# A change to a kernel

A Trainium2 kernel in raw Bass. Each change is traced through the code before it is run; then its result is given, and at the end why.

## The inputs

The reference program's inputs, by name, type and shape:

~~~text
L0_attn_x: float32 [4, 1024, 256]
L0_attn_Wz_f: float32 [256, 256]
L0_attn_bz_f: float32 [256]
L0_attn_Wh_f: float32 [256, 256]
L0_attn_bh_f: float32 [256]
L0_attn_Wz_b: float32 [256, 256]
L0_attn_bz_b: float32 [256]
L0_attn_Wh_b: float32 [256, 256]
L0_attn_bh_b: float32 [256]
L0_attn_W_out: float32 [512, 256]
L0_attn_b_out: float32 [256]
L0_ffn_wf: float32 [256, 256]
L0_ffn_uf: float32 [256, 256]
L0_ffn_bf: float32 [256]
L0_ffn_wi: float32 [256, 256]
L0_ffn_ui: float32 [256, 256]
L0_ffn_bi: float32 [256]
L0_ffn_wc: float32 [256, 256]
L0_ffn_uc: float32 [256, 256]
L0_ffn_bc: float32 [256]
L0_ffn_wo: float32 [256, 256]
L0_ffn_uo: float32 [256, 256]
L0_ffn_bo: float32 [256]
L0_ffn_in_c: float32 [256]
L0_c: float32 [4, 256]
L0_wmod: float32 [256, 1536]
L1_attn_Wq: float32 [256, 256]
L1_attn_Wk: float32 [256, 256]
L1_attn_Wv: float32 [256, 256]
L1_attn_lq1: float32 [8]
L1_attn_lq2: float32 [8]
L1_attn_lk1: float32 [8]
L1_attn_lk2: float32 [8]
L1_attn_Wo: float32 [256, 256]
L1_attn_bo: float32 [256]
L1_attn_ln1_g: float32 [256]
L1_attn_ln1_b: float32 [256]
L1_attn_ln2_g: float32 [256]
L1_attn_ln2_b: float32 [256]
L1_attn_W1: float32 [1024, 256]
L1_attn_b1: float32 [1024]
L1_attn_W2: float32 [256, 1024]
L1_attn_b2: float32 [256]
L1_ffn_w_red: float32 [256, 16]
L1_ffn_wg: float32 [8, 16]
L1_ffn_W1: float32 [8, 256, 512]
L1_ffn_b1: float32 [8, 512]
L1_ffn_W2: float32 [8, 512, 256]
L1_ffn_b2: float32 [8, 256]
L1_c: float32 [4, 256]
L1_wmod: float32 [256, 1536]
~~~

## The kernel

This version passes the check below. Parts that the changes do not touch are left out, as marked.

~~~python
from contextlib import ExitStack
import numpy as np
import concourse.bass as bass
from concourse import mybir
F32 = mybir.dt.float32
U32 = mybir.dt.uint32
I32 = mybir.dt.int32
ALU = mybir.AluOpType
ACT = mybir.ActivationFunctionType
AX = mybir.AxisListType
P = 128
B, S, DM = 4, 1024, 256
# ... lines 13 to 18 left out
EPS = 1e-5
LAMBDA_INIT = 0.8 - 0.6 * float(np.exp(-0.3 * 1.0))
# ... lines 21 to 30 left out
class Steps:
    def __init__(self, eng, sem, base=0):
        self.eng, self.sem, self.base, self.n = eng, sem, base, 0
    def did(self, ins):
        ins.then_inc(self.sem, 1)
        self.n += 1
        return self.base + self.n
    def then(self, ins):
        self.eng.wait_ge(self.sem, self.did(ins))
class Core:
# ... lines 41 to 46 left out
    def hold(self, eng, sem, value):
        eng.wait_ge(sem, value)
        eng.sem_inc(self.passed, 1)
    def sem(self, name):
        return self.ctx.enter_context(self.nc.semaphore(name))
# ... lines 52 to 56 left out
def gru_stats(c, dve, order, b):
    for t in range(TB):
        last = order.did(dve.bn_stats(c.gru_stats[:, t, :], x_tile(c, b, t)))
    c.hold(dve, order.sem, last)
# ... lines 61 to 63 left out
def gru_normalize(c, dve, b):
    dve.wait_ge(c.gru_rstd_ready, b + 1)
    for t in range(TB):
        last = dve.tensor_scalar(c.gru_xhat[:, t, :], x_tile(c, b, t), c.gru_mv[:, t, 0:1], c.gru_rs[:, t:t + 1],
                                 ALU.subtract, ALU.mult)
        if t % TJ == TJ - 1:
            last.then_inc(c.gru_xhat_ready, 1)
def gru_rstd(c, pool, b):
    c.hold(pool, c.gru_stats_ready, b + 1)
    pool.tensor_scalar(c.gru_ve[:], c.gru_mv[:, :, 1], EPS, None, ALU.add).then_inc(c.gru_pool_order, 1)
    pool.wait_ge(c.gru_pool_order, b + 1)
    pool.tensor_tensor(c.gru_rs[:], c.gru_ve[:], c.mhalf[:, 0:TB], ALU.pow).then_inc(c.gru_rstd_ready, 1)
def x_tile(c, b, t):
    return c.X[:, b * TJ + (t // TJ * TH + t % TJ), :]
def setup(c):
    nc, d = c.nc, c.d
    c.X = c.sb("X", [P, TILES, DM])
# ... lines 81 to 84 left out
    c.mhalf = c.sb("mhalf", [P, P])
# ... lines 86 to 101 left out
    with ExitStack() as own:
# ... lines 103 to 112 left out
        rows_stored, dve_order, ident_clear = c.sem("rows_stored"), c.sem("dve_order0"), c.sem("ident_clear")
        with nc.Block() as block:
            def load_x(eng, b, sem):
                for h in range(HALVES):
                    at = h * TH + b * TJ
                    eng.dma_start(c.X[:, at:at + TJ, :], d["x"][b, h * TJ * P:(h + 1) * TJ * P, :].rearrange(
                        "(t p) n -> p t n", p=P)).then_inc(sem, 16)
            @block.sync
            def _(sp):
# ... lines 122 to 128 left out
                sp.dma_start(c.wo[:, 4, :], r.broadcast_to([P, DM])).then_inc(c.gru_w_loaded, 16)
# ... lines 130 to 135 left out
                sp.dma_start(c.rows0[:], rows_dram[:, 0:2, :].unsqueeze(0).broadcast_to([P, B, 2, DM])
                             ).then_inc(c.rows_loaded, 16)
                sp.dma_start(c.rows1[:], rows_dram[:, 2:8, :].unsqueeze(0).broadcast_to([P, B, 6, DM])
                             ).then_inc(c.rows_loaded, 16)
            @block.gpsimd
            def _(pool):
                pool.memset(c.ones[:], 1.0)
                pool.memset(c.mhalf[:], -0.5)
# ... lines 144 to 171 left out
            def clamp_gate(dve, order, gate):
                order.then(dve.tensor_scalar(mag[:], gate, -1.0, None, ALU.mult))
                order.did(dve.scalar_tensor_tensor(mag[:], gate, 0.25, mag[:], ALU.max, ALU.max))
                order.then(dve.tensor_scalar(sgn[:], gate, 0.0, 2.0, ALU.is_ge, ALU.mult))
                order.then(dve.scalar_tensor_tensor(gate, sgn[:], 1.0, mag[:], ALU.subtract, ALU.mult)
                           )
            @block.vector
            def _(dve):
                order = Steps(dve, dve_order)
# ... lines 181 to 184 left out
                for q, name in enumerate(("bz_f", "bz_b")):
                    dve.tensor_scalar(c.nbz[:, q, :], c.cols[:, COL[name]:COL[name] + KD], -1.0, None, ALU.mult)
                dve.wait_ge(colp_ready, 1)
                for n, (l, j) in enumerate(COL_PARTS):
                    dve.tensor_scalar(c.modT[l][:, j * KD:(j + 1) * KD, :], colp[:, n], float(j in (1, 4)), None, ALU.add)
                for n in range(4):
                    dve.wait_ge(rowp_ready, n + 1)
                    order.then(dve.tensor_copy(rows[:, 2 * n:2 * n + 2, :],
# ... lines 193 to 195 left out
                for j in (3, 6):
                    dve.tensor_scalar(rows[:, j, :], rows[:, j, :], 1.0, None, ALU.add).then_inc(rows_ready, 1)
                clamp_gate(dve, order, rows[:, 4:8:3, :])
                dve.wait_ge(dve_order, order.n)
                dve.sem_inc(rows_ready, 1)
def gru(c):
    nc, d = c.nc, c.d
    c.phase = "gru_"
    with ExitStack() as own:
# ... lines 205 to 219 left out
        dve_order = c.sem("gru_dve_order")
# ... lines 221 to 224 left out
        with nc.Block() as block:
            @block.gpsimd
            def _(pool):
                pool.wait_ge(c.gru_w_loaded, 48)
                pool.wait_ge(c.rows_loaded, 32)
                def do_row(b, more):
# ... lines 231 to 234 left out
                    pool.tensor_tensor(wo_b[:], wo[:], ga.broadcast_to([P, 5, DM]), ALU.mult).then_inc(wo_ready, 1)
                batch_rows(pool, do_row)
            @block.scalar
            def _(act):
                def by_feature(b):
                    for n in range(4):
                        k, q = n // 2, n % 2
                        c.hold(act, tp_ready, b * 4 + n + 1)
# ... lines 243 to 309 left out
            def _(dve):
# ... lines 311 to 313 left out
                def do_row(b, more):
                    order = Steps(dve, dve_order, b * 16)
                    for u in range(4):
                        s = u % 2
                        dve.wait_ge(gates_ready, 4 + b * 16 + u * 4 + 4)
                        order.then(dve.scalar_tensor_tensor(SG[:, s, :], SG[:, s, :], 0.5, R[:, s, :], ALU.min, ALU.add))
                        order.then(dve.tensor_tensor(SG[:, s, :], SG[:, s, :], Z[:, s, :], ALU.mult))
# ... lines 321 to 323 left out
                        dve.tensor_tensor_scan(H[:, u, :], a, v, 0.0, ALU.mult, ALU.add).then_inc(scan_ready, 1)
# ... lines 325 to 329 left out
                    for n in range(4):
                        dve.wait_ge(op_ready, b * 4 + n + 1)
                        xs = c.X[:, bass.ds(b * TJ + (2 * n // TJ * TH + 2 * n % TJ), 2), :]
                        dve.tensor_tensor(xs, op[:, n % 2], xs, ALU.add).then_inc(op_free, 1)
                batch_rows(dve, do_row)
def ffn(c):
# ... lines 336 to 338 left out
    with ExitStack() as own:
# ... lines 340 to 360 left out
        dve_order, pool_order = c.sem("ffn_dve_order"), c.sem("ffn_pool_order")
        with nc.Block() as block:
            @block.sync
            def _(sp):
                sp.dma_start(bo[:], d["rows"][ROW["bo_ffn"]:ROW["bo_ffn"] + 1, :]).then_inc(w_loaded, 16)
                sp.wait_ge(zero_ready, 1)
                sp.dma_start(c.sorted_h.rearrange("(n p) m -> p n m", p=P),
                             zero[:].unsqueeze(1).broadcast_to([P, NT, DM])).then_inc(cleared, 16)
                sp.wait_ge(cleared, 16)
            @block.gpsimd
            def _(pool):
                pool.memset(zero[:], 0.0).then_inc(zero_ready, 1)
                def rstd(it):
                    c.hold(pool, stats_ready, it + 1)
                    pool.tensor_scalar(ve[:], mv[:, :, 1], EPS, None, ALU.add).then_inc(pool_order, 1)
                    pool.wait_ge(pool_order, it + 1)
                    pool.tensor_tensor(rs[:], ve[:], c.mhalf[:, 0:TJ], ALU.pow).then_inc(rstd_ready, 1)
                with pool.Fori(0, HALVES) as h:
# ... lines 379 to 381 left out
                    for n in range(8):
                        pool.wait_ge(tanh_ready, h * 8 + n + 1)
                        pool.tensor_tensor(Y[:, n % 2], Y[:, n % 2],
                                           c.rows0[:, n // 2, 1:2, :].broadcast_to([P, 2, DM]),
                                           ALU.mult).then_inc(scaled_ready, 1)
            @block.scalar
            def _(act):
                def evacuate(it, b):
                    for k in range(KD):
                        c.hold(act, tp_ready, it * 2 + k + 2)
# ... lines 392 to 461 left out
            def _(dve):
                def layernorm(it):
                    for t in range(TJ):
                        dve.bn_stats(stats[:, t, :], c.X[:, it * TJ + t, :]).then_inc(dve_order, 1)
                    c.hold(dve, dve_order, it * TJ + TJ)
# ... lines 467 to 471 left out
                    for t in range(TJ):
                        last = dve.tensor_scalar(xhat[:, t, :], c.X[:, it * TJ + t, :], mv[:, t, 0:1],
                                                 rs[:, t:t + 1], ALU.subtract, ALU.mult)
                    last.then_inc(xhat_ready, 1)
                def update(h, b, ch):
                    state = cT[:, :, ch * CH:(ch + 1) * CH]
                    dve.wait_ge(gates_ready, h * 2 * B + b * 2 + ch + 1)
                    dve.tensor_tensor(G[:, ch, 2], G[:, ch, 1], G[:, ch, 2], ALU.mult)
                    dve.tensor_tensor(state, G[:, ch, 0], state, ALU.mult).then_inc(c.updated, 1)
                    dve.wait_ge(c.updated, h * 2 * B + b * 2 + ch + 1)
                    dve.tensor_tensor(state, state, G[:, ch, 2], ALU.add).then_inc(c_ready, 1)
                dve.sem_inc(y_free, 2)
                with dve.Fori(0, HALVES) as h:
                    for ch in range(2):
                        dve.tensor_copy(cT[:, :, ch * CH:(ch + 1) * CH],
                                        c.cols[:, COL["in_c"]:COL["in_c"] + KD].unsqueeze(2).broadcast_to([P, KD, CH])
# ... lines 488 to 495 left out
                    for n in range(8):
                        xs = c.X[:, bass.ds(h * TH + 2 * n, 2), :]
                        dve.wait_ge(scaled_ready, h * 8 + n + 1)
                        dve.tensor_tensor(xs, xs, Y[:, n % 2], ALU.add).then_inc(y_free, 1)
H_, D_, DV = 16, 8, 16
NH = 2 * H_
GB = 16
G8 = P // GB
def attention_setup(c):
# ... lines 505 to 516 left out
    loaded, dve_order, exp_ready = c.sem("as_loaded"), c.sem("as_dve_order"), c.sem("as_exp_ready")
    c.credit = {n: c.sem("attn_" + n) for n in ("norm1_ready", "cp_ready")}
    with nc.Block() as block:
        @block.sync
        def _(sp):
# ... lines 522 to 528 left out
            sp.dma_start(lam_in[:].rearrange("p a b n -> p (a b n)"),
                         d["lam"].rearrange("a n -> (a n)").unsqueeze(0).broadcast_to([P, 4 * D_])).then_inc(loaded, 16)
            sp.wait_ge(loaded, 16 * 8)
        @block.scalar
        def _(act):
            act.wait_ge(dve_order, 2)
            act.activation(lam[:, 2:4], lam[:, 0:2], ACT.Exp).then_inc(exp_ready, 1)
        @block.vector
        def _(dve):
            order = Steps(dve, dve_order)
            dve.sem_inc(c.credit["norm1_ready"], 2)
            dve.sem_inc(c.credit["cp_ready"], 2)
            dve.wait_ge(loaded, 16 * 8)
            order.then(dve.tensor_tensor(lam_in[:, 0], lam_in[:, 0], lam_in[:, 1], ALU.mult))
            order.then(dve.tensor_reduce(lam[:, 0:2], lam_in[:, 0], AX.X, ALU.add))
            dve.wait_ge(exp_ready, 1)
            order.then(dve.scalar_tensor_tensor(lam[:, 0:1], lam[:, 3:4], LAMBDA_INIT, lam[:, 2:3],
                                                ALU.subtract, ALU.subtract))
            dve.tensor_scalar(c.combine[:, 1, :], c.combine[:, 1, :], lam[:, 0:1], None, ALU.mult)
def attention(c, h, own):
    nc = c.nc
    c.phase = "at_"
    AREA = TH * DM
    area0 = c.sb("area0", [P, AREA], ctx=own)
    area1 = c.sb("area1", [P, 2 * AREA], ctx=own)
    area2 = c.sb("area2", [P, 2 * AREA], ctx=own)
    tok = area0[:].rearrange("p (k t r g) -> p k t r g", k=KD, t=TJ, r=B)
    OT = area0[:].rearrange("p (a r g j) -> p a r g j", a=H_, r=4, g=GB)
    QK = area1[:].rearrange("p (n t d) -> p n t d", n=2 * NH, t=TH)
    VS = area1[:, 0:AREA].rearrange("p (u G n) -> p u G n", u=2, G=G8)
    VT = area1[:, AREA:].rearrange("p (g t d) -> p g t d", g=GB, t=TH)
    PN = area1[:, 0:AREA // 2].rearrange("p (s k n a) -> p s k n a", s=2, k=2, a=H_)
    attT = area1[:, AREA // 2:AREA * 3 // 4].rearrange("p (s t a) -> p s t a", s=2, t=TH)
    O = area1[:, AREA * 3 // 4:AREA].rearrange("p (s n) -> p s n", s=2)
    OK = area1[:, 0:AREA].rearrange("p (u G a d) -> p u G a d", u=2, G=G8, a=H_)
    QT = area2[:, 0:AREA].rearrange("p (g n) -> p g n", n=NH)
    KT = area2[:, AREA:].rearrange("p (g n) -> p g n", n=NH)
    oT = area2[:, 0:AREA].rearrange("p (k t r n g) -> p k t r n g", k=KD, t=4, r=4, g=2)
    SQ = area2[:, AREA:].rearrange("p (u n) -> p u n", u=2)
    stats = c.sb("stats", [P, 2, TJ, 6], ctx=own)
    mv = c.sb("mv", [P, 2, TJ, 2], ctx=own)
    ve = c.sb("ve", [P, 2, TJ], ctx=own)
    rs = c.sb("rs", [P, 2, TJ], ctx=own)
    xhat = area2[:, 0:TJ * DM].rearrange("p (t n) -> p t n", t=TJ)
    Kbd = c.sb("Kbd", [P, 2, G8, P], ctx=own)
    Qs = c.sb("Qs", [P, 2, G8, NH], ctx=own)
    Vbd = c.sb("Vbd", [P, 2, TH, P], ctx=own)
    T = c.sb("T", [P, 2, 4 * G8, NH], ctx=own)
    mx = c.sb("mx", [P, 2, 4 * G8], ctx=own)
    Z = c.sb("Z", [P, 2, 2, 4 * G8], ctx=own)
    ss = c.sb("ss", [P, 2, P], ctx=own)
    rr = c.sb("rr", [P, 2, P], ctx=own)
    work = c.ps("work", [P, 6, 512], ctx=own)
    tp = c.ps("tp", [P, KD, 512], ctx=own)
    SC = work[:, 0:4, 0:G8 * NH]
    CP = [work[:, 4, 0:4 * 64], tp[:, 0, 0:4 * 64]]
    PV = [work[:, 5], tp[:, 1]]
    QK0, HD0, V0, VT0, O0, F0, P0, JOBS = 0, 16, 32, 40, 48, 56, 64, 72
    by_act = [n < HD0 or (n % 2 == 0 and n < P0) for n in range(JOBS)]
    ACTS, DVES = sum(by_act), JOBS - sum(by_act)
    def emptied(n):
        return sum(1 for m in range(n + 1) if by_act[m] == by_act[n])
    sem = lambda n: c.sem("attn_" + n)
    stats_ready, rstd_ready = sem("stats_ready"), sem("rstd_ready")
    xn_ready, h1_ready, xhat_ready = sem("xn_ready"), sem("h1_ready"), sem("xhat_ready")
    tp_ready, hT_ready = sem("tp_ready"), sem("hT_ready")
    full, empty_a, empty_d = sem("bank_full"), sem("bank_empty_act"), sem("bank_empty_dve")
    kbd_ready, q_ready, vbd_ready = sem("kbd_ready"), sem("q_ready"), sem("vbd_ready")
    s_ready, s_free, t_ready, e_ready, rz_ready = sem("s_ready"), sem("s_free"), sem("t_ready"), sem("e_ready"), sem("rz_ready")
    norm0_ready, norm1_ready, cp_ready = sem("norm0_ready"), c.credit["norm1_ready"], c.credit["cp_ready"]
# ... lines 599 to 605 stand in the diff
        eng.wait_ge(*emptied_by(n, hh))
    def rounds(eng, do_round):
        with eng.Fori(0, GB // 2 - 1) as i2:
            for s in range(2):
                do_round(i2 * 2 + s, s, True)
        for s in range(2):
            do_round(GB - 2 + s, s, False)
    LN = [(0, 0), (0, 1), (1, 0), (0, 2), (1, 1), (0, 3), (1, 2), (1, 3)]
    with nc.Block() as block:
        def empty(n, copy):
            bank = work[:, n % 6, :]
            if n < V0:
                q, j = ((QT, n - HD0) if n < HD0 + 8 else (KT, n - HD0 - 8))
                return copy(q[:, :, 4 * j:4 * j + 4].rearrange("p g n -> p n g"),
                            bank.rearrange("p (n g) -> p n g", n=4))
            if n < VT0:
                u, G = (n - V0) // 4, 2 * ((n - V0) % 4)
                return copy(VS[:, u, G:G + 2, :], bank.rearrange("p (G n) -> p G n", G=2))
            if n < O0:
                u, d0 = (n - VT0) // 4, 4 * ((n - VT0) % 4)
                v = bank.rearrange("p (d r g j) -> p d r g j", d=4, r=2, g=GB)
                for r in range(2):
                    at = 8 * u + 4 * r
                    last = copy(VT[:, :, at:at + 4, d0:d0 + 4].rearrange("p g j d -> p d g j"), v[:, :, r])
                return last
            if n < F0:
                u, a = (n - O0) // 4, 4 * ((n - O0) % 4)
                return copy(OK[:, u, :, a:a + 4, :].rearrange("p G a d -> p a G d"),
                            bank.rearrange("p (a G d) -> p a G d", a=4, G=G8))
            u, k, g2 = (n - F0) // 4, (n - F0) // 2 % 2, (n - F0) % 2
# ... lines 636 to 642 stand in the diff
                order.then(pool.tensor_scalar(ve[:, kind], mv[:, kind, :, 1], EPS, None, ALU.add))
                pool.tensor_tensor(rs[:, kind], ve[:, kind], c.mhalf[:, 0:TJ], ALU.pow).then_inc(rstd_ready, 1)
            def affine(b):
                part = c.H1[:, b * TJ:(b + 1) * TJ, :]
                pool.wait_ge(xn_ready, h * B + b + 1)
                order.then(pool.tensor_tensor(part, part, c.rows1[:, b, 1:2, :].broadcast_to([P, TJ, DM]), ALU.mult))
                pool.tensor_tensor(part, part, c.rows1[:, b, 0:1, :].broadcast_to([P, TJ, DM]),
                                   ALU.add).then_inc(h1_ready, 1)
            rstd(0)
            affine(0)
            rstd(1)
            affine(1)
            rstd(2)
            rstd(3)
            affine(2)
            rstd(4)
            rstd(5)
            affine(3)
            rstd(6)
            rstd(7)
            def spread_v(i, s):
                pool.tensor_tensor(Vbd[:, s].rearrange("p t (G d) -> p t G d", d=DV),
                                   VT[:, bass.ds(i, 1), :, :].rearrange("p g t d -> p (g t) d").unsqueeze(2).broadcast_to([P, TH, G8, DV]),
                                   c.maskV[:].unsqueeze(1).unsqueeze(3).broadcast_to([P, TH, G8, DV]),
                                   ALU.mult).then_inc(vbd_ready, 1)
            emptied_wait(pool, O0 - 2, h)
            c.hold(pool, *emptied_by(O0 - 1, h))
            pool.memset(attT, 0.0).then_inc(padded, 1)
            for i in range(2):
                spread_v(i, i)
            def normalize(i, s):
                pool.wait_ge(rz_ready, h * GB + i + 1)
                pool.wait_ge(cp_ready, h * GB + i + 1)
                pool.tensor_tensor(PN[:, s, 1], T[:, s, :, H_:NH],
                                   Z[:, s, 1, :].unsqueeze(2).broadcast_to([P, 4 * G8, H_]),
                                   ALU.mult).then_inc(norm1_ready, 1)
            def do_round(i, s, more):
                if more or s == 0:
                    normalize(i + 1, 1 - s)
                if more:
                    pool.wait_ge(pv_ready, h * GB + i + 1)
# ... lines 684 to 695 stand in the diff
                for k in range(KD):
                    act.wait_ge(tp_ready, h * 2 * B + 2 * b + k + 1)
                    g, o = COL["ln1_g"] + k, COL["ln1_b"] + k
                    act.activation(tok[:, k, :, b, :], tp[:, k, :].rearrange("p (t g) -> p t g", t=TJ), ACT.Identity,
                                   bias=c.cols[:, o:o + 1], scale=c.cols[:, g:g + 1]).then_inc(hT_ready, 1)
            def copy(out, in_):
                return act.copy(out, in_)
            for b in range(B):
                to_hT(b)
                for t in range(TJ):
                    n = QK0 + b * TJ + t
                    act.wait_ge(full, h * JOBS + n + 1)
                    copy(QK[:, :, n, :], work[:, n % 6, :].rearrange("p (n d) -> p n d", d=D_)).then_inc(empty_a, 1)
            for n in range(HD0, O0):
                if by_act[n]:
                    act.wait_ge(full, h * JOBS + n + 1)
                    empty(n, copy).then_inc(empty_a, 1)
            def take_q(i, s):
                c.hold(act, empty_d, h * DVES + emptied(V0 - 1))
                copy(Qs[:, s], QT[:, bass.ds(i * G8, G8), :]).then_inc(q_ready, 1)
            for i in range(2):
                take_q(i, i)
            def exponent(i, s):
                act.wait_ge(t_ready, h * GB + i + 1)
                act.activation(T[:, s], T[:, s], ACT.Exp).then_inc(e_ready, 1)
            def take_att(i, s):
                act.wait_ge(cp_ready, h * GB + i + 3)
                copy(attT[:, s, :, 0:H_], CP[s].rearrange("p (t a) -> p t a", a=H_)).then_inc(att_ready, 1)
            def do_round(i, s, more):
                if more:
                    c.hold(act, s_ready, h * GB + i + 1)
                    take_q(i + 2, s)
                if more or s == 0:
                    exponent(i + 1, 1 - s)
                act.wait_ge(pv_ready, h * GB + i + 1)
                copy(O[:, s], PV[s]).then_inc(o_copied, 1)
                if more or s == 0:
                    take_att(i + 1, 1 - s)
                c.hold(act, o_turned, h * GB + i + 1)
                copy(OT[:, :, :, bass.ds(i, 1), :].rearrange("p a r g j -> p (r g) j a"),
                     PV[s].rearrange("p (r j a) -> p r j a", r=4, j=4)[:, :, :, 0:H_]).then_inc(o_ready, 1)
            exponent(0, 0)
            act.wait_ge(padded, h + 1)
            take_att(0, 0)
            rounds(act, do_round)
            for u in range(2):
                for n in range(O0 + 4 * u, O0 + 4 * u + 4):
                    if by_act[n]:
                        act.wait_ge(full, h * JOBS + n + 1)
                        empty(n, copy).then_inc(empty_a, 1)
# ... lines 746 to 751 stand in the diff
                    empty(n, copy).then_inc(empty_a, 1)
        @block.tensor
        def _(pe):
            def bank_free(n):
                if n >= 6:
                    emptied_wait(pe, n - 6, h)
            for b in range(B):
                pe.wait_ge(xhat_ready, h * B + b + 1)
                if b:
                    pe.wait_ge(hT_ready, h * 2 * B + 2 * b)
                for k in range(KD):
                    for t in range(TJ):
                        last = pe.transpose(tp[:, k, t * P:(t + 1) * P], xhat[:, t, k * P:(k + 1) * P], c.ident[:])
                    last.then_inc(tp_ready, 1)
                pe.wait_ge(hT_ready, h * 2 * B + 2 * b + 2)
                for t in range(TJ):
                    n = QK0 + b * TJ + t
                    bank_free(n)
                    for k in range(KD):
                        last = pe.matmul(work[:, n % 6, :], tok[:, k, t, b, :], c.w_qk[:, k, :],
                                         start=(k == 0), stop=(k == KD - 1))
                    last.then_inc(full, 1)
            emptied_wait(pe, HD0 - 1, h)
            for n in range(HD0, V0):
                bank_free(n)
                for q in range(4):
                    hd = 4 * (n - HD0) + q
                    last = pe.transpose(work[:, n % 6, q * P:(q + 1) * P], QK[:, hd].rearrange("p t d -> p (t d)"), c.ident[:])
                last.then_inc(full, 1)
            eight = tok.rearrange("p k t (u r) (n g) -> p k t u (r n) g", u=2, g=2)
            for n in range(V0, VT0):
                u, G = (n - V0) // 4, 2 * ((n - V0) % 4)
                bank_free(n)
                for q in range(2):
                    for k in range(KD):
                        last = pe.matmul(work[:, n % 6, q * DM:(q + 1) * DM], eight[:, k, (G + q) % 4, u, :, (G + q) // 4],
                                         c.w_v[:, k, :], start=(k == 0), stop=(k == KD - 1))
                last.then_inc(full, 1)
            for n in range(VT0, O0):
                u, d0 = (n - VT0) // 4, 4 * ((n - VT0) % 4)
                if n in (VT0, VT0 + 4):
                    emptied_wait(pe, V0 + 4 * u + 2, h)
                    emptied_wait(pe, V0 + 4 * u + 3, h)
                bank_free(n)
                v = VS[:, u].rearrange("p G (n d) -> p (G n) d", d=DV)
                for q in range(4):
                    last = pe.transpose(work[:, n % 6, q * P:(q + 1) * P], v[:, :, d0 + q], c.ident[:])
                last.then_inc(full, 1)
            emptied_wait(pe, O0 - 2, h)
            emptied_wait(pe, O0 - 1, h)
            def scores(i, s):
                pe.wait_ge(kbd_ready, h * GB + i + 1)
                c.hold(pe, q_ready, h * GB + i + 1)
                for g in range(G8):
                    for q in range(4):
                        rows = slice(32 * q, 32 * q + 32)
                        j, g2 = g // 2, g % 2
                        last = pe.matmul(SC[NH * j:NH * (j + 1), q, g2 * P:(g2 + 1) * P], Qs[rows, s, g, :],
                                         Kbd[rows, s, g, :], start=True, stop=True)
                last.then_inc(s_ready, 1)
            def combine(i, s):
                pe.wait_ge(norm0_ready, h * GB + i + 1)
                pe.wait_ge(norm1_ready, h * GB + i + 3)
# ... lines 815 to 822 left out
            def do_round(i, s, more):
                pe.wait_ge(vbd_ready, h * GB + i + 1)
                pe.wait_ge(att_ready, h * GB + i + 1)
# ... lines 826 to 830 left out
                if more:
                    pe.wait_ge(s_free, h * GB + i + 2)
# ... lines 833 to 835 left out
                pe.wait_ge(o_copied, h * GB + i + 1)
# ... lines 837 to 840 left out
            pe.wait_ge(s_free, h * GB + 1)
# ... lines 842 to 844 left out
            pe.wait_ge(o_ready, h * GB + GB)
# ... lines 846 to 853 left out
            for n in range(F0, P0):
                u, k, G = (n - F0) // 4, (n - F0) // 2 % 2, 4 * ((n - F0) % 2)
                bank_free(n)
                pe.wait_ge(ok_ready, h * 2 + u + 1)
# ... lines 858 to 873 left out
                    last = pe.matmul(work[:, n % 6, q * DM:(q + 1) * DM], c.ones[:], c.bo1[:], start=False, stop=True)
                last.then_inc(full, 1)
        @block.vector
        def _(dve):
            order = Steps(dve, dve_order, h * (8 + 2 * GB))
            def layernorm(n):
                kind, b = LN[n]
                if kind == 1:
                    dve.wait_ge(h1_ready, h * B + b + 1)
                src = [c.X[:, h * TH + (b * TJ + t), :] if kind == 0 else c.H1[:, b * TJ + t, :] for t in range(TJ)]
                for t in range(TJ):
                    last = dve.bn_stats(stats[:, kind, t, :], src[t])
                c.hold(dve, dve_order, order.did(last))
                for t in range(TJ):
                    last = dve.bn_aggr(mv[:, kind, t, :], stats[:, kind, t, :])
                last.then_inc(stats_ready, 1)
                dve.wait_ge(rstd_ready, h * 8 + n + 1)
                if kind == 1 and b:
                    dve.wait_ge(tp_ready, h * 2 * B + 2 * b)
                for t in range(TJ):
                    dst = c.H1[:, b * TJ + t, :] if kind == 0 else xhat[:, t, :]
                    last = dve.tensor_scalar(dst, src[t], mv[:, kind, t, 0:1], rs[:, kind, t:t + 1],
                                             ALU.subtract, ALU.mult)
                last.then_inc(xn_ready if kind == 0 else xhat_ready, 1)
            for n in range(8):
                layernorm(n)
            for n in range(HD0, O0):
                if not by_act[n]:
                    dve.wait_ge(full, h * JOBS + n + 1)
                    empty(n, dve.tensor_copy).then_inc(empty_d, 1)
            def spread_k(i, s):
                dve.tensor_tensor(Kbd[:, s].rearrange("p g (t n) -> p g t n", t=4),
                                  KT[:, bass.ds(i * G8, G8), :].unsqueeze(2).broadcast_to([P, G8, 4, NH]),
                                  c.maskK[:].unsqueeze(1).unsqueeze(3).broadcast_to([P, G8, 4, NH]),
                                  ALU.mult).then_inc(kbd_ready, 1)
            emptied_wait(dve, V0 - 2, h)
            for i in range(2):
                spread_k(i, i)
            def do_round(i, s, more):
                flat = T[:, s].rearrange("p (r g) n -> p r (g n)", r=4)
                at = h * (8 + 2 * GB) + 8 + 2 * i
                dve.wait_ge(s_ready, h * GB + i + 1)
                dve.wait_ge(norm1_ready, h * GB + i + 1)
                dve.tensor_scalar(flat, SC, 0.0, -FMAX, ALU.min, ALU.max).then_inc(dve_order, 1)
                dve.wait_ge(dve_order, at + 1)
                dve.scalar_tensor_tensor(flat, SC, 0.0, flat, ALU.max, ALU.add).then_inc(s_free, 1)
                dve.wait_ge(s_free, h * GB + i + 1)
                dve.tensor_reduce(mx[:, s], T[:, s], AX.X, ALU.max).then_inc(dve_order, 1)
                dve.wait_ge(dve_order, at + 2)
                dve.tensor_scalar(mx[:, s], mx[:, s], FMAX, None, ALU.min).then_inc(c.clamped, 1)
                dve.wait_ge(c.clamped, h * GB + i + 1)
                dve.scalar_tensor_tensor(T[:, s], T[:, s], FMAX, mx[:, s].unsqueeze(2).broadcast_to([P, 4 * G8, NH]),
                                         ALU.min, ALU.subtract).then_inc(t_ready, 1)
                if more:
                    spread_k(i + 2, s)
                dve.wait_ge(e_ready, h * GB + i + 1)
                dve.tensor_reduce(Z[:, s, 0], T[:, s], AX.X, ALU.add).then_inc(c.summed, 1)
                dve.wait_ge(c.summed, h * GB + i + 1)
                dve.reciprocal(Z[:, s, 1], Z[:, s, 0]).then_inc(rz_ready, 1)
                dve.wait_ge(rz_ready, h * GB + i + 1)
                dve.wait_ge(cp_ready, h * GB + i + 1)
                dve.tensor_tensor(PN[:, s, 0], T[:, s, :, 0:H_],
# ... lines 936 to 953 stand in the diff
                    empty(n, dve.tensor_copy).then_inc(empty_d, 1)
            for n in range(P0, JOBS):
                m = 2 * (n - P0)
                dve.wait_ge(full, h * JOBS + n + 1)
                dve.tensor_tensor(c.H1[:, m:m + 2, :], c.H1[:, m:m + 2, :],
                                  work[:, n % 6, :].rearrange("p (q n) -> p q n", q=2), ALU.add).then_inc(empty_d, 1)
FF = 1024
def mlp(c, h, own):
    nc, d = c.nc, c.d
    c.phase = "ml_"
    MF = FF // P
    w1 = c.sb("w1", [P, KD, FF], ctx=own)
    w2 = c.sb("w2", [P, MF, DM], ctx=own)
    b2 = c.sb("b2", [1, DM], ctx=own)
    stats = c.sb("stats", [P, TJ, 6], ctx=own)
    mv = c.sb("mv", [P, TJ, 2], ctx=own)
    ve = c.sb("ve", [P, TJ], ctx=own)
    rs = c.sb("rs", [P, TJ], ctx=own)
    xhat = c.sb("xhat", [P, 2, TJ, DM], ctx=own)
    hT = c.sb("hT", [P, 2, KD, TJ * P], ctx=own)
    rT = c.sb("rT", [P, 2, MF, TJ * P], ctx=own)
    tp = c.ps("tp", [P, KD, 512], ctx=own)
    f1 = c.ps("f1", [P, 4, 512], ctx=own)
    f2 = c.ps("f2", [P, 2, 2, DM], ctx=own)
    sem = lambda n: c.sem("mlp_" + n)
    w_loaded, stats_ready, rstd_ready, xhat_ready = sem("w_loaded"), sem("stats"), sem("rstd"), sem("xhat")
    tp_ready, hT_ready, f1_ready, rT_ready = sem("tp"), sem("hT"), sem("f1"), sem("rT")
    f2_ready, f2_free = sem("f2"), sem("f2_free")
    dve_order, pool_order, sum_order = sem("dve_order"), sem("pool_order"), sem("sum_order")
    with nc.Block() as block:
        @block.sync
        def _(sp):
            sp.dma_start(w1[:], d["w1"].rearrange("(k p) n -> p k n", p=P)).then_inc(w_loaded, 16)
            sp.dma_start(w2[:], d["w2"].rearrange("(k p) n -> p k n", p=P)).then_inc(w_loaded, 16)
            sp.dma_start(b2[:], d["rows"][ROW["b2_attn"]:ROW["b2_attn"] + 1, :]).then_inc(w_loaded, 16)
        @block.gpsimd
        def _(pool):
            for b in range(B):
                c.hold(pool, stats_ready, h * B + b + 1)
                pool.tensor_scalar(ve[:], mv[:, :, 1], EPS, None, ALU.add).then_inc(pool_order, 1)
                pool.wait_ge(pool_order, h * B + b + 1)
                pool.tensor_tensor(rs[:], ve[:], c.mhalf[:, 0:TJ], ALU.pow).then_inc(rstd_ready, 1)
        @block.scalar
        def _(act):
            for b in range(B):
                for k in range(KD):
                    act.wait_ge(tp_ready, h * 2 * B + 2 * b + k + 1)
                    g, o = COL["ln2_g"] + k, COL["ln2_b"] + k
                    act.activation(hT[:, b % 2, k, :], tp[:, k, :], ACT.Identity,
                                   bias=c.cols[:, o:o + 1], scale=c.cols[:, g:g + 1]).then_inc(hT_ready, 1)
                if b >= 2:
                    act.wait_ge(f2_ready, h * 2 * B + 2 * (b - 1))
                for m in range(MF):
                    act.wait_ge(f1_ready, h * B * MF + b * MF + m + 1)
                    col = COL["b1"] + m
                    act.activation(rT[:, b % 2, m, :], f1[:, m % 4, :], ACT.Relu,
                                   bias=c.cols[:, col:col + 1]).then_inc(rT_ready, 1)
        @block.tensor
        def _(pe):
            def up(b):
                pe.wait_ge(xhat_ready, h * B + b + 1)
# ... lines 1015 to 1047 left out
        def _(dve):
            def layernorm(b):
                for t in range(TJ):
                    last = dve.bn_stats(stats[:, t, :], c.H1[:, b * TJ + t, :])
                last.then_inc(dve_order, 1)
                c.hold(dve, dve_order, h * B + b + 1)
# ... lines 1054 to 1059 left out
                for t in range(TJ):
                    last = dve.tensor_scalar(xhat[:, b % 2, t, :], c.H1[:, b * TJ + t, :], mv[:, t, 0:1],
                                             rs[:, t:t + 1], ALU.subtract, ALU.mult)
# ... lines 1063 to 1065 left out
            for b in range(B):
                if b + 2 < B:
                    layernorm(b + 2)
                for n in range(2):
                    m = 2 * b + n
                    y = c.H1[:, 2 * m:2 * m + 2, :]
                    xs = c.X[:, bass.ds(h * TH + 2 * m, 2), :]
                    dve.wait_ge(f2_ready, h * 2 * B + m + 1)
                    dve.tensor_tensor(y, y, f2[:, n], ALU.add).then_inc(f2_free, 1)
                    dve.wait_ge(f2_free, h * 2 * B + m + 1)
                    dve.tensor_tensor(y, y, c.rows1[:, b, 2:3, :].broadcast_to([P, 2, DM]), ALU.mult
                                      ).then_inc(sum_order, 1)
                    dve.wait_ge(sum_order, h * 2 * B + m + 1)
                    dve.tensor_tensor(xs, xs, y, ALU.add)
E_, HM, GR = 8, 512, 16
NT = TILES + E_ - 1
def moe(c, out):
# ... lines 1083 to 1086 left out
    sem = lambda n: c.sem("moe_" + n)
    with ExitStack() as own:
# ... lines 1089 to 1097 left out
        with ExitStack() as st:
# ... lines 1099 to 1133 left out
            dve_order, pool_order, sent = sem("dve_order"), sem("pool_order"), sem("sent")
# ... lines 1135 to 1138 left out
            with nc.Block() as block:
                @block.sync
                def _(sp):
# ... lines 1142 to 1146 left out
                    sp.dma_start(b1[:].rearrange("p e n -> p (e n)"), d["moe_b1"].rearrange("e n -> (e n)").unsqueeze(0)
                                 .broadcast_to([P, E_ * HM])).then_inc(w_loaded, 16)
                    sp.dma_start(b2[:].rearrange("p e n -> p (e n)"), d["moe_b2"].rearrange("e n -> (e n)").unsqueeze(0)
                                 .broadcast_to([P, E_ * DM])).then_inc(w_loaded, 16)
                @block.gpsimd
                def _(pool):
                    pool.memset(full1[:], 1.0).then_inc(const_ready, 1)
                    pool.memset(upper[:], 1.0).then_inc(pool_order, 1)
# ... lines 1155 to 1158 left out
                    pool.wait_ge(pool_order, 1)
                    pool.affine_select(out=upper[:], in_=upper[:], compare_op=ALU.is_gt, fill=0.0,
                                       base=0, pattern=[[1, P]], channel_multiplier=-1).then_inc(const_ready, 1)
                    def rstd(q, s):
                        c.hold(pool, stats_ready, q + 1)
                        pool.tensor_scalar(ve[:, s], mv[:, s, :, 1], EPS, None, ALU.add).then_inc(pool_order, 1)
                        pool.wait_ge(pool_order, q + 2)
                        pool.tensor_tensor(rs[:, s], ve[:, s], c.mhalf[:, 0:TJ], ALU.pow).then_inc(rstd_ready, 1)
                    with pool.Fori(0, HALVES) as hh:
                        rstd(hh * B, 0)
                        for b in range(B):
# ... lines 1170 to 1172 left out
                            c.hold(pool, xhat_ready, hh * B + b + 1)
                            pool.tensor_tensor(rows, xhat[:, b % 2], c.rows1[:, b, 4:5, :].broadcast_to([P, TJ, DM]),
                                               ALU.mult).then_inc(rows_scaled, 1)
                            c.hold(pool, rows_scaled, hh * B + b + 3)
                            pool.tensor_tensor(rows, rows, c.rows1[:, b, 3:4, :].broadcast_to([P, TJ, DM]),
                                               ALU.add).then_inc(rows_ready, 1)
# ... lines 1179 to 1185 left out
                def _(act):
                    act.wait_ge(norm_ready, 1)
                    act.activation(wsq[:], np_[0:GR, 0:E_], ACT.Sqrt).then_inc(sqrt_ready, 1)
# ... lines 1189 to 1235 left out
                def _(dve):
                    order = Steps(dve, dve_order)
                    dve.wait_ge(r_loaded, 32)
                    dve.tensor_tensor(wsq[:], wgT[:], wgT[:], ALU.mult).then_inc(wsq_ready, 1)
                    dve.wait_ge(sqrt_ready, 1)
                    order.then(dve.tensor_scalar(wsq[:], wsq[:], 1e-4, None, ALU.max))
                    order.then(dve.reciprocal(wsq[:], wsq[:]))
                    dve.tensor_tensor(wgT[:], wgT[:], wsq[:], ALU.mult).then_inc(wg_ready, 1)
                    dve.sem_inc(lp_free, 1)
                    dve.sem_inc(rows_scaled, 2)
                    def layernorm(q, s):
                        for t in range(TJ):
                            last = dve.bn_stats(stats[:, s, t, :], c.X[:, q * TJ + t, :])
                        last.then_inc(ln_order, 1)
                        c.hold(dve, ln_order, q + 1)
# ... lines 1251 to 1255 left out
                        for t in range(TJ):
                            last = dve.tensor_scalar(xhat[:, s, t, :], c.X[:, q * TJ + t, :],
                                                     mv[:, s, t, 0:1], rs[:, s, t:t + 1], ALU.subtract, ALU.mult)
# ... lines 1259 to 1269 left out
                    def over_e(x):
                        return x.unsqueeze(2).broadcast_to([P, TILES, E_])
                    def over_t(x):
                        return x.unsqueeze(1).broadcast_to([P, TILES, E_])
                    order.then(dve.tensor_reduce(mx[:], L[:], AX.X, ALU.max))
                    dve.tensor_tensor(W[:], L[:], over_e(mx[:]), ALU.subtract).then_inc(m_ready, 1)
                    order.then(dve.tensor_tensor(L[:], L[:], over_e(mx[:]), ALU.is_equal))
                    order.then(dve.scalar_tensor_tensor(L[:], L[:], -float(E_), over_t(iota[:]), ALU.mult, ALU.add))
                    order.then(dve.tensor_reduce(mx[:], L[:], AX.X, ALU.min))
                    dve.tensor_tensor(O[:], L[:], over_e(mx[:]), ALU.is_equal).then_inc(o_ready, 1)
                    dve.wait_ge(exp_ready, 1)
                    order.then(dve.tensor_reduce(tmp[:], W[:], AX.X, ALU.add))
                    order.then(dve.reciprocal(score[:], tmp[:]))
                    dve.wait_ge(count_ready, 1)
                    order.then(dve.tensor_copy(W[:], tot[:, 0:TILES * E_].rearrange("p (t e) -> p t e", e=E_)))
                    dve.wait_ge(o_ready, 1)
                    for e in range(E_):
                        order.did(dve.tensor_tensor_scan(L[:, :, e], full1[:, 0:TILES], W[:, :, e], 0.0,
                                                           ALU.mult, ALU.add))
                    dve.wait_ge(dve_order, order.n)
                    order.then(dve.tensor_scalar(cnt[:, 0, :], L[:, TILES - 1, :], float(P - 1), None, ALU.add))
                    order.then(dve.tensor_tensor(L[:], L[:], W[:], ALU.subtract))
                    order.then(dve.tensor_tensor(L[:], L[:], pre[:, 0:TILES * E_].rearrange("p (t e) -> p t e", e=E_),
                                                 ALU.add))
                    order.then(dve.tensor_copy(cnt_i[:], cnt[:, 0, :]))
                    order.then(dve.tensor_scalar(cnt_i[:], cnt_i[:], 7, None, ALU.arith_shift_right))
                    order.then(dve.tensor_copy(cnt[:, 1, :], cnt_i[:]))
                    order.then(dve.tensor_tensor_scan(cnt[:, 2, :], full1[:, 0:E_], cnt[:, 1, :], 0.0, ALU.mult, ALU.add))
                    order.then(dve.tensor_tensor(cnt[:, 3, :], cnt[:, 2, :], cnt[:, 1, :], ALU.subtract))
                    order.then(dve.scalar_tensor_tensor(L[:], over_t(cnt[:, 3, :]), float(P), L[:], ALU.mult, ALU.add))
                    order.then(dve.tensor_tensor(L[:], L[:], O[:], ALU.mult))
                    order.then(dve.tensor_reduce(tmp[:], L[:], AX.X, ALU.add))
                    dve.tensor_copy(pos[:], tmp[:]).then_inc(pos_ready, 1)
                    order.then(dve.tensor_tensor(ends[:], cnt[:, 2, :].unsqueeze(1).broadcast_to([P, NT, E_]),
                                                 tile_no[:].unsqueeze(2).broadcast_to([P, NT, E_]), ALU.is_le))
                    order.then(dve.tensor_reduce(tile_no[:], ends[:], AX.X, ALU.add))
                    order.then(dve.tensor_scalar(tile_no[:], tile_no[:], float(E_ - 1), None, ALU.min))
                    dve.tensor_copy(expert[:], tile_no[0:1, :])
        with ExitStack() as st:
# ... lines 1309 to 1328 left out
            with nc.Block() as block:
# ... lines 1330 to 1401 left out
                def _(dve):
# ... lines 1403 to 1408 left out
                    def add_b1(n, j):
                        e = expert_of(n)
                        dve.wait_ge(up_ready, n + 1)
                        dve.tensor_tensor(a[:, j % 2, :], up[:, j % 2, :], b1[:, bass.ds(e, 1), :].rearrange(
                            "p o n -> p (o n)"), ALU.add).then_inc(up_free, 1)
                    def do_tile(n, turn, j):
# ... lines 1415 to 1419 left out
                        dve.tensor_tensor(ys[:, j % 3, :], dn[:, j % 2, 0:DM], b2[:, bass.ds(e, 1), :].rearrange(
                            "p o n -> p (o n)"), ALU.add).then_inc(ys_ready, 1)
                    add_b1(0, 0)
                    tiles(dve, do_tile)
        with ExitStack() as st:
# ... lines 1425 to 1427 left out
            with nc.Block() as block:
# ... lines 1429 to 1437 left out
                def _(dve):
                    for t in range(TILES):
                        b = t % TH // TJ
                        dve.wait_ge(taken[t % 8], 16 * (t // 8) + 16)
                        dve.scalar_tensor_tensor(y[:, t % 8, :], y[:, t % 8, :], score[:, t:t + 1], c.rows1[:, b, 5, :],
                                                 ALU.mult, ALU.mult).then_inc(gated, 1)
                        dve.wait_ge(gated, t + 1)
                        dve.tensor_tensor(c.X[:, t, :], c.X[:, t, :], y[:, t % 8, :], ALU.add).then_inc(x_ready, 1)
                @block.sync
                def _(sp):
                    for h in range(HALVES):
                        for b in range(B):
                            at = h * TH + b * TJ
                            sp.wait_ge(x_ready, at + TJ)
                            sp.dma_start(out[b, h * TJ * P:(h + 1) * TJ * P, :].rearrange("(t p) n -> p t n", p=P),
                                         c.X[:, at:at + TJ, :]).then_inc(stored, 16)
# ... lines 1454 to 1523 left out
~~~

## The check

Each version is built for the chip and then run in the instruction-level simulator with its race detector on. The run must end, and the outputs must be finite and agree with the reference within bounds. A version can fail by a data race, a semaphore race, a deadlock, NaN or inf, wrong values, a read of memory that it has not written, or a refusal by the build. The simulator fills memory that was never written with NaN and refuses most reads of bytes that still belong to an earlier tile.

## Change 1, to the kernel above

~~~diff
--- before.py
+++ after.py
@@ -599,7 +599,7 @@
     att_ready, pv_ready, o_ready = sem("att_ready"), sem("pv_ready"), sem("o_ready")
     padded, o_copied, o_turned = sem("padded"), sem("o_copied"), sem("o_turned")
     sq_ready, ss_ready, rr_ready, ok_ready = sem("sq_ready"), sem("ss_ready"), sem("rr_ready"), sem("ok_ready")
-    dve_order, pool_order = sem("dve_order"), sem("pool_order")
+    dve_order, pool_order, tail_order = sem("dve_order"), sem("pool_order"), sem("tail_order")
     def emptied_by(n, hh):
         return (empty_a, hh * ACTS + emptied(n)) if by_act[n] else (empty_d, hh * DVES + emptied(n))
     def emptied_wait(eng, n, hh):
@@ -636,7 +636,7 @@
             return copy(oT[:, k, :, 2 * u:2 * u + 2, :, g2], bank.rearrange("p (t r n) -> p t r n", t=4, r=2))
         @block.gpsimd
         def _(pool):
-            order = Steps(pool, pool_order, h * 16)
+            order = Steps(pool, pool_order, h * 12)
             def rstd(n):
                 kind, b = LN[n]
                 c.hold(pool, stats_ready, h * 8 + n + 1)
@@ -684,12 +684,6 @@
                     spread_v(i + 2, s)
             normalize(0, 0)
             rounds(pool, do_round)
-            pool.wait_ge(norm1_ready, h * GB + GB + 2)
-            for u in range(2):
-                c.hold(pool, ss_ready, h * 2 + u + 1)
-                order.then(pool.tensor_scalar(ss[:, u], ss[:, u], 1.0 / DV, EPS, ALU.mult, ALU.add))
-                c.hold(pool, pool_order, order.did(pool.tensor_tensor(rr[:, u], ss[:, u], c.mhalf[:], ALU.pow)))
-                pool.tensor_scalar(rr[:, u], rr[:, u], 1.0 - LAMBDA_INIT, 0.0, ALU.mult, ALU.add).then_inc(rr_ready, 1)
         @block.scalar
         def _(act):
             def to_hT(b):
@@ -746,6 +740,8 @@
                 emptied_wait(act, O0 + 4 * u + 2, h)
                 emptied_wait(act, O0 + 4 * u + 3, h)
                 act.activation(SQ[:, u], OK[:, u].rearrange("p G a d -> p (G a d)"), ACT.Square).then_inc(sq_ready, 1)
+                act.wait_ge(ss_ready, h * 2 + u + 1)
+                act.activation(rr[:, u], ss[:, u], ACT.Sqrt).then_inc(rr_ready, 1)
             for n in range(F0, P0):
                 if by_act[n]:
                     act.wait_ge(full, h * JOBS + n + 1)
@@ -936,18 +932,20 @@
                                   Z[:, s, 1, :].unsqueeze(2).broadcast_to([P, 4 * G8, H_]),
                                   ALU.mult).then_inc(norm0_ready, 1)
             rounds(dve, do_round)
+            tail = Steps(dve, tail_order, h * 4)
             for u in range(2):
                 for n in range(O0 + 4 * u, O0 + 4 * u + 4):
                     if not by_act[n]:
                         dve.wait_ge(full, h * JOBS + n + 1)
                         empty(n, dve.tensor_copy).then_inc(empty_d, 1)
                 dve.wait_ge(sq_ready, h * 2 + u + 1)
-                dve.tensor_reduce(ss[:, u], SQ[:, u].rearrange("p (n d) -> p n d", d=DV), AX.X,
-                                  ALU.add).then_inc(ss_ready, 1)
-            for u in range(2):
+                tail.then(dve.tensor_reduce(ss[:, u], SQ[:, u].rearrange("p (n d) -> p n d", d=DV), AX.X, ALU.add))
+                dve.tensor_scalar(ss[:, u], ss[:, u], 1.0 / DV, EPS, ALU.mult, ALU.add).then_inc(ss_ready, 1)
                 dve.wait_ge(rr_ready, h * 2 + u + 1)
+                tail.then(dve.reciprocal(rr[:, u], rr[:, u]))
                 o = OK[:, u].rearrange("p G a d -> p (G a) d")
-                dve.tensor_tensor(o, o, rr[:, u].unsqueeze(2).broadcast_to([P, P, DV]), ALU.mult).then_inc(ok_ready, 1)
+                dve.scalar_tensor_tensor(o, o, 1.0 - LAMBDA_INIT, rr[:, u].unsqueeze(2).broadcast_to([P, P, DV]),
+                                         ALU.mult, ALU.mult).then_inc(ok_ready, 1)
             for n in range(F0, P0):
                 if not by_act[n]:
                     dve.wait_ge(full, h * JOBS + n + 1)
~~~

### Trace

**Step 1. Hunks in order.**
- Semaphores: adds `tail_order = sem("tail_order")`.
- Pool base: `Steps(pool, pool_order, h * 16)` becomes `h * 12`.
- Pool tail: removes the wait on `norm1_ready`, two holds on `ss_ready`, two on `pool_order`, and six instructions over `ss`, `rr` and `c.mhalf`.
- ScalarE: after each `Square`, a wait on `ss_ready` and a `Sqrt` from `ss[:, u]` to `rr[:, u]`, incrementing `rr_ready`.
- VectorE: a `tail` counter with base `h * 4`; the two `u` loops merge. The scale-and-EPS step moves here, followed by a reciprocal and a `scalar_tensor_tensor` on `OK`.

**Step 2. Does base 12 match the remaining pool increments?** `rstd` has one `order.then` and runs 8 times. `affine` has one and runs 4 times. That is 12 per half. The removed code added `order.then` and `order.did` for each `u`, 4 in all, which made 16. At h=0 the values are 1..12. At h=1 the first wait asks for 13 and the semaphore holds 12 before that increment. Each wait needs exactly its own increment, provided the unprinted pool lines carry no `order` step. The old total of 16 = 12 + 4 confirms that they carry none.

**Step 3. Does base 4 match the tail?** Each `u` has `tail.then(reduce)` and `tail.then(reciprocal)`. At h=0, u=0 the waits are 1 and 2; at u=1 they are 3 and 4. At h=1 they are 5 to 8. Only VectorE increments `tail_order`, and a wait stands after each increment, so no foreign increment can meet one. `dve_order` keeps its stride of `8 + 2 * GB` = 40: 8 from `layernorm` and 2 per round, none in the tail before or after.

**Step 4. Who else used the removed waits?** The pool wait asked for `h * GB + 18` on `norm1_ready`, which is the pool's own last normalize plus the credit of 2. Does anything now write over `PN` too early? `PN` is `area1[:, 0:AREA // 2]`, the same bytes as `OK[:, 0]`. `combine` in the PE waits for `norm1_ready` at `h * GB + i + 3`, which for i=15 is the same 18. The PE's later `full` increments for n=48 onward follow that wait, and the `OK` copies wait for `full`. The pool's write is therefore ordered before them without the removed line. The lines that call `combine(15, ...)` are left out, but the diff does not alter them.

The removed holds also incremented `c.passed`. No printed line waits on that semaphore; the lines of `Core` that create it are left out.

**Step 5. Can the engines lock at u=0?** The new VectorE loop blocks on `rr_ready` before it empties banks of u=1.
- `by_act` is true for even n here, so ScalarE empties 48 and 50 and VectorE 49 and 51.
- ScalarE waits for `full` of 48 and 50, then `emptied_wait` on 50 (its own) and 51 (VectorE's). VectorE supplies 49 and 51 before its wait on `sq_ready`.
- `Square` gives `sq_ready` = 1. VectorE reduces, scales and gives `ss_ready` = 1. ScalarE wakes, and `Sqrt` gives `rr_ready` = 1. VectorE continues and gives `ok_ready` = 1.

Could the PE be stuck meanwhile? Before n=48 it waits for `o_ready` at `h * GB + GB`, which ScalarE gives in its rounds, before any new wait. n=54 needs 48 and n=55 needs 49, both taken before any new wait. No cycle at u=0.

**Step 6. u=1 and the F jobs.** ScalarE takes 52 and 54, VectorE 53 and 55. ScalarE waits for VectorE's 55; VectorE reaches it after u=0, which needs only `Sqrt` of u=0, already issued by ScalarE. Counts: `sq_ready` 2, `ss_ready` 2, `rr_ready` 2, `ok_ready` 2. The PE at F0=56 needs bank 50 and `ok_ready` `h * 2 + 1`; at n=60 it needs `h * 2 + 2`. VectorE finishes both `u` before its F copies, and ScalarE finishes both before its own. At h=1 the values are 3 and 4 for each. The chain moves on.

**Step 7. Are the `OK` accesses ordered?** Formerly all eight `OK` copies came before the first in-place multiply. Now `OK[:, 0]` is rewritten while the PE and both copiers still work on u=1. `OK[:, u]` holds 8·16·16 = 2048 elements, so the halves are bytes 0–8191 and 8192–16383 of the area and are disjoint. ScalarE's `Square` reads `OK[:, 0]`, and VectorE waited for `sq_ready` before it wrote. ScalarE's own copies 48 and 50 completed before `Square`, through `emptied_wait(act, O0 + 2, h)`. For u=1, `Square` writes `SQ[:, 1]`; `SQ` halves are 2048 elements and disjoint too. `oT` lies in the other half of `area2`.

**Step 8. Same-engine dependences on VectorE.** The Trainium skill, page "VectorE: DVE Perf Modes", says the DRAIN does not make a same-engine read after write safe. Reduce to `tensor_scalar` on `ss`: `tail.then` waits. `Sqrt` output to reciprocal: `rr_ready`. In-place reciprocal to the `OK` multiply: the second `tail.then`. The final multiply signals `ok_ready` itself. On ScalarE, `Sqrt` reads nothing that `Square` wrote. ScalarE's `Sqrt` reads `ss` only after the increment on the second writer, the scaled one.

What about h=1 overwriting `ss` and `rr`? VectorE's writes of `ss` follow `rr_ready`, hence the read. ScalarE's new `Sqrt` at h=1 waits for an `ss_ready` that VectorE gives after its h=0 multiply in queue order, with many waited instructions between. That closes the reuse of `rr`.

**Step 9. Are operands legal, with matching shapes?** `ss[:, u]` and `rr[:, u]` are [128, 128] fp32 in SBUF. `o` is [P, 128, 16], and `rr[:, u].unsqueeze(2).broadcast_to([P, P, DV])` is the same shape. The new three-operand form has an immediate scalar, and its inputs both cover all partitions, so they start in one quadrant; the hang condition does not arise. `Sqrt` is a ScalarE function, and the skill says the compiler puts a table load before each activation that needs one. `Sqrt` is already used in `moe`.

**Step 10. Values.** Old: (s/16 + EPS)^-0.5 · (1 − LAMBDA_INIT), multiplied into o. New: sqrt(s/16 + EPS), reciprocal, then (o · (1 − LAMBDA_INIT)) · rr. These are equal up to rounding. The square-root argument is at least 1e-5, so no zero reaches the reciprocal. The skill's ScalarE page measures `Sqrt` at up to 58 ULP on [1, 2), a relative error of a few 1e-6. `rr` is written before it is first read.

**Step 11. One more semaphore.** The core has 256, of which some are reserved. The printed code names fewer, though some creation lines are left out, so the total cannot be formed. No buffer grows.

**Step 12. Weighing.** The riskiest new access is VectorE's in-place write of `OK[:, 0]` while u=1 is still being filled. `dve.wait_ge(sq_ready, h * 2 + u + 1)` and the disjoint halves close it. The interleaved `ss_ready`/`rr_ready` handshake has a forward order, and both counter bases match. The remaining doubt is in the unprinted parts, such as any user of `c.passed`. The forecast is a pass.

Verdict before the run: it passes the check (chance of passing: 89 in 100).

### Result

The version passed the check.

## Why change 1 passed

A near version deadlocked:

~~~text
DeadlockException: Deadlock detected!
simulate(): machine quiescent with 27 timeline(s) still parked — deadlock:
  core 0 I-1944: parked on SemWait { wait: SyncWait { sync_type: semaphore, id: 181, ant_name: Some("attn_pool_order"), wait_mode: sem_ge_reg, wait_value: None, wait_reg: Some("Pool_tmp_1941") }, receive_overhead_ns: 35 }
  core 0 I-2126: parked on SemWait { wait: SyncWait { sync_type: semaphore, id: 156, ant_name: Some("attn_tp_ready"), wait_mode: sem_ge_reg, wait_value: None, wait_reg: Some("Activation_tmp_2123") }, receive_overhead_ns: 8 }
[cut]
~~~

From that version to this one:

~~~diff
--- before.py
+++ after.py
@@ -637,5 +637,5 @@
         @block.gpsimd
         def _(pool):
-            order = Steps(pool, pool_order, h * 16)
+            order = Steps(pool, pool_order, h * 12)
             def rstd(n):
                 kind, b = LN[n]
~~~

The place that could most easily have broken is the base of the Pool counter. `Steps.then` increments its semaphore and then waits for `self.base + self.n`, so the base for half `h` must equal the increments already made.

The removed tail held one `order.then` and one `order.did` for each of two `u`, 4 per half. What remains is 8 from `rstd` and 4 from `affine`, 12 per half, and `order = Steps(pool, pool_order, h * 12)` matches. At h=1 the first wait asks for 13, which its own instruction supplies.

The near version kept `h * 16`. There the first `order.then` at h=1 waits for 17 while the semaphore reaches only 13. The message shows this kind of wait: I-1944 is parked on `attn_pool_order` against a register, `Pool_tmp_1941`. It prints no value, so the 17 comes from the code. The `attn_tp_ready` wait of I-2126 is likely a consequence: without `rs` there is no new `xhat`, no transpose and no `tp_ready`.

The new handshake also moves forward. VectorE empties its banks before it waits on `sq_ready`, and ScalarE issues `Sqrt` right after `Square`. The rule that decides the case comes from the code.

On a chip. No chip run of this version is shown, and a pass in the simulator leaves that open.

The trace in hindsight. The forecast was right. Step 2 decided it: it recounted 8 + 4 = 12 and set 13 against 13 at h=1, which is exactly the difference from the near version. Step 4 rested partly on left-out lines: those that call `combine`, those that issue the PE's jobs 48 to 55, and the creation of `c.passed`. Step 11 could not form the semaphore total. The pass settles, for the simulator only, that these left-out parts and the build accept the change.

To carry over. When a change removes instructions that increment a semaphore whose waits are based on `h` times a constant, recount the increments left per half and compare them with the constant at h=1, since h=0 hides a wrong base.
